# A change to a kernel

A Trainium2 kernel in raw Bass for eight cores. Each change is traced through the code before it is run; then its result is given, and at the end why.

## The inputs

From the reference program:

~~~python
kernel_name = 'mk_macaron_d1_jaxref_1024_153f2c'
def setup_inputs(seed: int = 0):
    np.random.seed(seed)
    _w = jnp.asarray
    def _L0_attn_setup():
        import jax, jax.numpy as jnp
        import numpy as np
        B, S, D = (4, 4096, 1024)
        C = 8.0
        key = jax.random.key(seed)
        k_x, k_wa, k_wx, k_ba, k_bx, k_lam = jax.random.split(key, 6)
        x = jax.random.normal(k_x, (B, S, D), dtype=jnp.float32)
        std = 1.0 / np.sqrt(D)
        Wa = jax.random.normal(k_wa, (D, D), dtype=jnp.float32) * std
        Wx = jax.random.normal(k_wx, (D, D), dtype=jnp.float32) * std
        ba = jax.random.normal(k_ba, (D,), dtype=jnp.float32) * 0.02
        bx = jax.random.normal(k_bx, (D,), dtype=jnp.float32) * 0.02
        u = jax.random.uniform(k_lam, (D,), dtype=jnp.float32, minval=0.9, maxval=0.999)
        Lam = -jnp.log(jnp.power(u, -1.0 / C) - 1.0)
        return {'x': x, 'Wa': Wa, 'Wx': Wx, 'ba': ba, 'bx': bx, 'Lam': Lam}
    _L0_attn_in = _L0_attn_setup()
    def _L0_ffn_setup():
        import jax, jax.numpy as jnp
        import numpy as np
        EPS = 1e-05
        def rmsnorm(x):
            return x * jax.lax.rsqrt(jnp.mean(x * x, axis=-1, keepdims=True) + EPS)
        def act_quant(x):
            scale = 127.0 / jnp.clip(jnp.max(jnp.abs(x), axis=-1, keepdims=True), 1e-05)
            q = jnp.clip(jnp.round(x * scale), -128.0, 127.0) / scale
            return x + jax.lax.stop_gradient(q - x)
        def weight_quant(w):
            scale = 1.0 / jnp.clip(jnp.mean(jnp.abs(w)), 1e-05)
            q = jnp.clip(jnp.round(w * scale), -1.0, 1.0) / scale
            return w + jax.lax.stop_gradient(q - w)
        def bitlinear(x, w, b):
            xq = act_quant(rmsnorm(x))
            wq = weight_quant(w)
            return jnp.einsum('bsd,fd->bsf', xq, wq) + b
        key = jax.random.key(seed)
        k0, k1, k2 = jax.random.split(key, 3)
        B, S, D, F = (2, 8192, 1024, 4096)
        x = jax.random.normal(k0, (B, S, D), dtype=jnp.float32)
        w1 = jax.random.normal(k1, (F, D), dtype=jnp.float32) * (1.0 / np.sqrt(D))
        b1 = jnp.zeros((F,), dtype=jnp.float32)
        w2 = jax.random.normal(k2, (D, F), dtype=jnp.float32) * (1.0 / np.sqrt(F))
        b2 = jnp.zeros((D,), dtype=jnp.float32)
        return {'x': x, 'w1': w1, 'b1': b1, 'w2': w2, 'b2': b2}
    _L0_ffn_in = _L0_ffn_setup()
    _d = {
        "L0_attn_x": _L0_attn_in["x"],
        "L0_attn_Wa": _L0_attn_in["Wa"],
        "L0_attn_Wx": _L0_attn_in["Wx"],
        "L0_attn_ba": _L0_attn_in["ba"],
        "L0_attn_bx": _L0_attn_in["bx"],
        "L0_attn_Lam": _L0_attn_in["Lam"],
        "L0_ffn_w1": _L0_ffn_in["w1"],
        "L0_ffn_b1": _L0_ffn_in["b1"],
        "L0_ffn_w2": _L0_ffn_in["w2"],
        "L0_ffn_b2": _L0_ffn_in["b2"],
    }
    _x0 = _d["L0_attn_x"]
    _d["L0_attn_x"] = jax.random.normal(jax.random.fold_in(jax.random.key(seed), 1), (16, 4096, 1024), dtype=_x0.dtype)
    del _x0
    return _d
~~~

## The kernel

This version passes the check below. Parts that the changes do not touch are left out, as marked.

~~~python
import numpy as np
import ml_dtypes
from contextlib import ExitStack
import concourse.bass as bass
import concourse.mybir as mybir
from concourse.bass_utils import run_bass_kernel_spmd
F32 = mybir.dt.float32
BF16 = mybir.dt.bfloat16
F16 = mybir.dt.float16
F8 = mybir.dt.float8e4
I8 = mybir.dt.int8
AF = mybir.ActivationFunctionType
ALU = mybir.AluOpType
AX = mybir.AxisListType
D = 1024
F = 4096
NCORES = 8
EPS = 1e-5
C_GRIF = 8.0
ENGINES = ("sync", "tensor", "vector", "scalar", "gpsimd")
class Sched:
    DONE = {"tensor": "sT", "vector": "sV", "scalar": "sS", "gpsimd": "sG"}
    def __init__(self, nc, semnames):
        self.nc = nc
        self.sems = {}
        self.count = {n: 0 for n in semnames}
        self.semnames = semnames
        self.q = {e: [] for e in ENGINES}
        self.entry = {}
    def make_sems(self, stack):
        for n in self.semnames:
            self.sems[n] = stack.enter_context(self.nc.semaphore(n))
    def fence(self, toks):
        self.entry = {e: list(toks) for e in ENGINES}
    def queue(self, eng, fn, sem, n, waits):
        waits = [w for w in list(waits) + self.entry.pop(eng, []) if w is not None]
        for s, v in waits:
            if v > self.count[s]:
                raise AssertionError(f"wait on future {s}: {v} > {self.count[s]}")
        self.q[eng].append((tuple(waits), fn, sem, n))
        self.count[sem] += n
        return (sem, self.count[sem])
    def put(self, eng, fn, waits=()):
        return self.queue(eng, fn, self.DONE[eng], 1, waits)
    def dma(self, sem, dst, src, waits=()):
        return self.queue("sync", lambda q: q.dma_start(dst, src), sem, 16, waits)
    def tok(self, sem):
        return (sem, self.count[sem])
    def flush(self, block):
# ... lines 50 to 53 left out
            def body(engine, ops=ops):
                passed = {}
                for waits, fn, sem, n in ops:
                    for s, v in waits:
                        if passed.get(s, 0) >= v:
                            continue
                        engine.wait_ge(self.sems[s], v)
                        passed[s] = v
                    fn(engine).then_inc(self.sems[sem], n)
            getattr(block, eng)(body)
        self.q = {e: [] for e in ENGINES}
def build_program(B_core=2, S_seq=4096):
    NTOK = B_core * S_seq
    GPERSEQ = S_seq // 128
    nc = bass.Bass("TRN2", target_bir_lowering=False)
    x_in = nc.dram_tensor("L0_attn_x", [B_core, S_seq, D], F32, kind="ExternalInput").ap()
    wa_in = nc.dram_tensor("L0_attn_Wa", [D, D], F32, kind="ExternalInput").ap()
    wx_in = nc.dram_tensor("L0_attn_Wx", [D, D], F32, kind="ExternalInput").ap()
    ba_in = nc.dram_tensor("L0_attn_ba", [D], F32, kind="ExternalInput").ap()
    bx_in = nc.dram_tensor("L0_attn_bx", [D], F32, kind="ExternalInput").ap()
    lam_in = nc.dram_tensor("L0_attn_Lam", [D], F32, kind="ExternalInput").ap()
    w1_in = nc.dram_tensor("L0_ffn_w1", [F, D], F32, kind="ExternalInput").ap()
    b1_in = nc.dram_tensor("L0_ffn_b1", [F], F32, kind="ExternalInput").ap()
    w2_in = nc.dram_tensor("L0_ffn_w2", [D, F], F32, kind="ExternalInput").ap()
    b2_in = nc.dram_tensor("L0_ffn_b2", [D], F32, kind="ExternalInput").ap()
    id_f_in = nc.dram_tensor("ident_f32", [128, 128], F32, kind="ExternalInput").ap()
    nc.dram_tensor("ident_f16", [128, 128], F16, kind="ExternalInput")
    id_b_in = nc.dram_tensor("ident_bf16", [128, 128], BF16, kind="ExternalInput").ap()
    y_out = nc.dram_tensor("y", [B_core, S_seq, D], F32, kind="ExternalOutput").ap()
    xs1 = nc.dram_tensor("xs1", [B_core, S_seq, D], F32, kind="Internal").ap()
    xs2 = nc.dram_tensor("xs2", [B_core, S_seq, D], F32, kind="Internal").ap()
    wg = nc.dram_tensor("wg", [8, 128, 2 * D], BF16, kind="Internal").ap()
    sch = Sched(nc, ["sC", "sW", "sLA", "sLB", "sOA", "sOB", "sGL", "sGO", "sWA", "sWB", "sWC",
                     "sT", "sV", "sS", "sG"]
                + [f"sR{i}" for i in range(34)] + [f"sH{i}" for i in range(6)])
    put, dma = sch.put, sch.dma
    def gtile(g):
        return g // GPERSEQ, (g % GPERSEQ) * 128
    with ExitStack() as top:
        sch.make_sems(top)
        sb = lambda name, shape, dt=F32: top.enter_context(nc.sbuf_tensor(name, shape, dt))
        w1T = sb("w1T", [128, 8 * F], F8)
        w2T = sb("w2T", [128, 32 * D], F8)
        ident_f = sb("ident_f", [128, 128])
        ident_b = sb("ident_b", [128, 128], BF16)
        nhalf = sb("nhalf", [128, 1])
        coef_h = sb("coef_h", [128, 8])
        ba_h = sb("ba_h", [128, 8])
        bx_h = sb("bx_h", [128, 8])
        carry = sb("carry", [128, 8])
        wM1 = sb("wM1", [128, 1])
        wM2h = sb("wM2h", [128, 1])
        sw1 = sb("sw1", [128, 1])
        sw2 = sb("sw2", [128, 1])
        def weights(early):
            NB = 26
            with ExitStack() as ph:
                psb = lambda n, shape, dt=F32: ph.enter_context(
                    nc.sbuf_tensor("p0" + n, shape, dt))
                ring = [psb(f"_ring{i}", [128, 1024]) for i in range(NB)]
                junk = psb("_junk", [128, 1024], BF16)
                t8 = [psb(f"_t8{i}", [128, 1024], I8) for i in range(4)]
                ones = psb("_ones", [128, 128])
                sums = psb("_sums", [128, 64])
                tot = psb("_tot", [128, 4])
                vec8 = [psb(f"_vec{i}", [8, 128]) for i in range(3)]
                pq = [ph.enter_context(nc.psum_tensor(f"p0_q{i}", [128, 1024], BF16))
                      for i in range(4)]
                pc = ph.enter_context(nc.psum_tensor("p0_c", [128, 512], F32))
                buf = [r[:] for r in ring]
                buf += [w2T[:, i * 4096:(i + 1) * 4096].bitcast(F32) for i in range(8)]
                put("vector", lambda v: v.memset(nhalf[:], -0.5))
                t_ones = put("vector", lambda v: v.memset(ones[:], 1.0))
                slot_free = [None] * len(buf)
                slot_load = [None] * len(buf)
                issued = [0]
                st = {}
                def load_to(i, src):
                    slot_load[i] = dma(f"sR{i}", buf[i], src, [slot_free[i], slot_load[i]])
                    return i, slot_load[i]
                def fetch(src):
                    i = issued[0] % NB
                    issued[0] += 1
                    return load_to(i, src) + (issued[0],)
                def abs_sum(i, ld, n):
                    if n % 2 == 0:
                        t = put("scalar", lambda s: s.activation(
                            junk[:], buf[i], AF.Abs, accum_out=sums[:, n:n + 1]),
                            waits=[ld, st.get("junk")])
                        st["junk"] = t
                    else:
                        t = put("vector", lambda v: v.tensor_reduce(
                            sums[:, n:n + 1], buf[i], axis=AX.X, op=ALU.add,
                            apply_absolute_value=True), waits=[ld])
                    slot_free[i] = t
                    st["sum" + t[0]] = t
                def mean(n0, sw, wm, deq, c):
                    a = put("vector", lambda v: v.reduce_sum(
                        tot[:, c:c + 1], sums[:, n0:n0 + 32], axis=AX.X),
                        waits=[st["sumsS"], st["sumsV"]])
                    a = put("tensor", lambda t: t.matmul(
                        pc[:, c:c + 1], ones[:], tot[:, c:c + 1], start=True, stop=True),
                        waits=[a, t_ones])
                    a = put("vector", lambda v: v.tensor_scalar(
                        tot[:, c + 2:c + 3], pc[:, c:c + 1], 1.0 / (F * D), EPS,
                        op0=ALU.mult, op1=ALU.max), waits=[a])
                    st["pc"] = a
                    t_s = put("vector", lambda v: v.reciprocal(sw[:], tot[:, c + 2:c + 3]),
                              waits=[a])
                    put("vector", lambda v: v.tensor_single_scalar(
                        wm[:], tot[:, c + 2:c + 3], deq, op=ALU.mult), waits=[a])
                    return t_s
                def ternary(i, ld, sw, t_s, n, dst, on_vector):
                    b = n % 4
                    t_q = put("vector", lambda v: v.tensor_single_scalar(
                        t8[b][:], buf[i], sw[:], op=ALU.mult),
                        waits=[ld, t_s, st.get("tmm%d" % b)])
                    slot_free[i] = t_q
                    words = t8[b][:].bitcast(BF16)
                    for k in range(4):
                        t_m = put("tensor", lambda t, k=k: t.transpose(
                            pq[b][:, k * 128:(k + 1) * 128],
                            words[:, k * 128:(k + 1) * 128], ident_b[:]),
                            waits=[t_q, t_c, st.get("tev%d" % b)] if k == 0 else [])
                    st["tmm%d" % b] = t_m
                    src = pq[b][:, 0:512].bitcast(I8).rearrange("p (k c i) -> p k i c", k=4, i=2)
                    out = dst.rearrange("p (k i) c -> p k i c", i=2)
                    if on_vector:
                        t_e = put("vector", lambda v: v.tensor_scalar(
                            out, src, 1.0, -1.0, op0=ALU.min, op1=ALU.max,
                            saturate=False), waits=[t_m])
                    else:
                        t_e = put("scalar", lambda s: s.activation(
                            out, src, AF.Sign, saturate=False), waits=[t_m])
                    st["tev%d" % b] = t_e
                w1r = w1T[:].rearrange("p (k f) -> p k f", k=8)
                w2r = w2T[:].rearrange("p (k d) -> p k d", k=32)
                def rows1(c):
                    return w1_in[c * 128:(c + 1) * 128, :]
                def rows2(c):
                    d, f = c // 4 * 128, c % 4 * 1024
                    return w2_in[d:d + 128, f:f + 1024]
                def dst1(c):
                    return w1r[:, :, c * 128:(c + 1) * 128]
                def dst2(c):
                    db, fq = c // 4, c % 4
                    return w2r[:, fq * 8:(fq + 1) * 8, db * 128:(db + 1) * 128]
                held = {}
                for c in range(32):
                    held[c] = load_to(NB + c, rows1(c)) if c < 8 else fetch(rows1(c))[:2]
                    abs_sum(*held[c], c)
                dma("sC", ident_f[:], id_f_in)
                dma("sC", ident_b[:], id_b_in)
                for i, vin in enumerate((lam_in, ba_in, bx_in)):
                    dma("sC", vec8[i][:], vin.rearrange("(c p) -> c p", p=128))
                t_c = sch.tok("sC")
                t_s1 = mean(0, sw1, wM1, 1.0 / 127.0, 0)
                n = 0
                held2 = {}
                for c in list(range(8, 32)) + list(range(8)):
                    ternary(*held[c], sw1, t_s1, n, dst1(c), n % 8 == 7)
                    held2[n] = fetch(rows2(n))
                    abs_sum(*held2[n][:2], 32 + n)
                    n += 1
                for i, (dst, mul) in enumerate(((coef_h, 1.0), (ba_h, 0.5), (bx_h, 0.5))):
                    t_v = put("tensor", lambda t, i=i: t.transpose(
                        pc[:, 8 + i * 8:16 + i * 8], vec8[i][:], ident_f[0:8, 0:8]),
                        waits=[t_c, st["pc"]])
                    t_v = put("vector", lambda v, i=i, dst=dst, mul=mul:
                              v.tensor_single_scalar(dst[:], pc[:, 8 + i * 8:16 + i * 8],
                                                     mul, op=ALU.mult), waits=[t_v])
                    st["pc"] = t_v
                    if i == 0:
                        t_l = t_v
                t_l = put("scalar", lambda s: s.activation(
                    coef_h[:], coef_h[:], AF.Exp, scale=-1.0), waits=[t_l])
                t_l = put("scalar", lambda s: s.activation(
                    coef_h[:], coef_h[:], AF.Ln, bias=1.0), waits=[t_l])
                put("vector", lambda v: v.tensor_single_scalar(
                    coef_h[:], coef_h[:], -0.5 * C_GRIF, op=ALU.mult), waits=[t_l])
                early()
                t_s2 = mean(32, sw2, wM2h, 0.5 / 127.0, 1)
                late = [c for c in range(32) if issued[0] - held2[c][2] < NB]
                again = [c for c in range(32) if c not in late]
                for c in late:
                    ternary(*held2[c][:2], sw2, t_s2, n, dst2(c), n % 3 == 2)
                    n += 1
                    if again:
                        e = again.pop(0)
                        held2[e] = fetch(rows2(e))
                        late.append(e)
            return [sch.tok(s) for s in ("sT", "sV", "sS")]
        def plan():
            n_tiles = NTOK // 128
            n1 = n3 = 0
            slots = []
            while n3 < n_tiles:
                i = len(slots)
                due = n1 < n_tiles and 1 + 3 * (n1 // 2) - (n1 % 2 == 0) <= i
                if not due and n3 < n_tiles and i >= 5 + 3 * (n3 // 2) + 6 and n3 < n1:
                    slots.append((3, n3))
                    n3 += 1
                elif n1 < n_tiles:
                    slots.append((1, n1))
                    n1 += 1
                else:
                    slots.append(None)
            return slots
        def stream_phase():
            NX = 4
            NW = 3
            TW = 256
            NG = NTOK // TW
            PERSEQ = S_seq // TW
            slots = plan()
            tiles = [s for s in slots if s is not None]
            tile_at = {}
            for j, s in enumerate(slots):
                if s is not None:
                    tile_at[j] = len(tile_at)
            with ExitStack() as ph:
                psb = lambda n, shape, dt=F32: ph.enter_context(nc.sbuf_tensor(n, shape, dt))
                b2c = psb("f_b2c", [128, D])
                xb = [psb(f"f_xb{i}", [128, D]) for i in range(NX)]
                xc = psb("f_xc", [128, D])
                q1 = psb("f_q1", [128, D], I8)
                q1T = [psb(f"f_q1T{i}", [128, D], F16) for i in range(2)]
                bnb = psb("f_bnb", [128, 12])
                cols = [psb(f"f_col{i}", [128, 32]) for i in range(3)]
                aux = [ph.enter_context(nc.psum_tensor(f"aux{i}", [128, 512], F32))
                       for i in range(2)]
                with nc.Block("stream") as blk:
                    T = [dict() for _ in tiles]
                    G = [dict() for _ in range(NG)]
# ... lines 288 to 293 left out
                    def tile(j):
                        return tile_at.get(j)
                    def before(n, k):
                        return T[n - k] if n >= k else {}
                    def next_aux():
                        i = aux_n[0] % 2
                        aux_n[0] += 1
                        return i
                    def col(n, i, w=1):
                        return cols[n % 3][:, i:i + w]
                    MEAN, VAR, MX1, S1, VV, KK, C1, GM, MX2, S2, SQ, MS, RS, C2 = (
                        0, 1, 2, 3, 4, 5, 6, 8, 12, 13, 14, 16, 17, 18)
                    def load(n):
                        kind, m = tiles[n]
                        waits = [before(n, NX).get("stored"), before(n, 2).get("load")]
                        if kind == 3:
                            waits.append(G[m // 2]["stored"])
                        b, r = gtile(m)
                        T[n]["load"] = dma("sLA" if n % 2 == 0 else "sLB", xb[n % NX][:],
                                           (x_in if kind == 1 else xs2)[b, r:r + 128, :], waits)
                    def stats(n):
                        tj = T[n]
                        x = xb[n % NX]
                        prev3 = before(n, 3)
                        put("vector", lambda v: v.bn_stats(bnb[:, 0:6], x[:, 0:512]),
                            waits=[tj["load"], before(n, 1).get("mv")])
                        a = put("vector", lambda v: v.bn_stats(bnb[:, 6:12], x[:, 512:1024]))
                        mv = put("vector", lambda v: v.bn_aggr(col(n, MEAN, 2), bnb[:]),
                                 waits=[a, prev3.get("out"), prev3.get("c2"), prev3.get("q2")])
                        tj["mv"] = mv
                        tj["xc"] = put("vector", lambda v: v.tensor_single_scalar(
                            xc[:], x[:], col(n, MEAN), op=ALU.subtract),
                            waits=[mv, before(n, 1).get("q1")])
                        tj["xb2"] = put("gpsimd", lambda g: g.tensor_tensor(
                            x[:], x[:], b2c[:], op=ALU.add), waits=tok_b2 + [tj["xc"]])
                    def quant1(n):
                        tj = T[n]
                        mx = put("vector", lambda v: v.reduce_max(
                            col(n, MX1), xc[:], axis=AX.X, apply_absolute_value=True),
                            waits=[tj["xc"]])
                        a = put("vector", lambda v: v.tensor_scalar(
                            col(n, S1), col(n, MX1), 1e-10, 1.0 / 127.0,
                            op0=ALU.max, op1=ALU.mult), waits=[mx])
                        s1 = put("vector", lambda v: v.reciprocal(col(n, S1), col(n, S1)),
                                 waits=[a])
                        tj["q1"] = put("scalar", lambda s: s.activation(
                            q1[:], xc[:], AF.Copy, scale=col(n, S1)),
                            waits=[s1, before(n, 1).get("t1")])
                        a = put("gpsimd", lambda g: g.tensor_scalar(
                            col(n, VV), col(n, VAR), 1.0 + EPS, EPS * EPS,
                            op0=ALU.mult, op1=ALU.add), waits=[tj["mv"]])
                        a = put("gpsimd", lambda g: g.tensor_tensor(
                            col(n, KK), col(n, VV), nhalf[:], op=ALU.pow), waits=[a])
                        a = put("gpsimd", lambda g: g.tensor_scalar(
                            col(n, C1), col(n, MX1), col(n, KK), EPS,
                            op0=ALU.mult, op1=ALU.max), waits=[a, mx])
                        tj["c1"] = put("gpsimd", lambda g: g.tensor_tensor(
                            col(n, C1), col(n, C1), wM1[:], op=ALU.mult), waits=[a])
                    def transp(src, blocks, dst, waits_pe, waits_act):
                        i = next_aux()
                        words = src.bitcast(BF16)
                        out = aux[i][:].bitcast(BF16)
                        for c in range(blocks):
                            a = put("tensor", lambda t, c=c: t.transpose(
                                out[:, c * 128:(c + 1) * 128],
                                words[:, c * 128:(c + 1) * 128], ident_b[:]),
                                waits=(waits_pe + aux_free[i]) if c == 0 else [])
                        pair = out[:, 0:blocks * 128].bitcast(I8).rearrange(
                            "p (c t i) -> p c i t", t=128, i=2)
# ... lines 363 to 367 left out
                    def t1(n):
                        T[n]["t1"], T[n]["q1T"] = transp(
                            q1[:], 4, q1T[n % 2][:], [T[n]["q1"]], [before(n, 2).get("mm1")])
                    def mm1(n, p):
                        tj = T[n]
                        i = p % 2
# ... lines 374 to 382 left out
                        tj["mm1"] = a
                    def evict1(n, p):
                        tj = T[n]
                        prev = before(n, 1)
                        i = p % 2
                        sl = slice(p * 1024, (p + 1) * 1024)
                        ev = put("vector", lambda v: v.scalar_tensor_tensor(
                            hg[:, sl], pm[i][:], col(n, C1), b1c[:, sl],
                            op0=ALU.mult, op1=ALU.add),
                            waits=[tj["mm1"], tj["c1"], prev.get("q2"), prev.get("sq"), tok_b1])
                        pm_free[i] = ev
                        tj["gelu%d" % p] = put("scalar", lambda s: s.activation(
                            hg[:, sl], hg[:, sl], AF.Gelu), waits=[ev])
                    def gmax(n, p):
                        sl = slice(p * 1024, (p + 1) * 1024)
                        T[n]["gm"] = put("vector", lambda v: v.reduce_max(
                            col(n, GM + p), hg[:, sl], axis=AX.X, apply_absolute_value=True),
                            waits=[T[n]["gelu%d" % p]])
                    def square(n, hf):
                        tj = T[n]
                        sl = slice(hf * 2048, (hf + 1) * 2048)
                        tj["sq"] = put("scalar", lambda s: s.activation(
                            sqj[:], hg[:, sl], AF.Square, accum_out=col(n, SQ + hf)),
                            waits=[tj["gelu%d" % (2 * hf + 1)], tj.get("sq"),
                                   before(n, 1).get("sq")])
                    def scale2(n):
                        tj = T[n]
                        mx = put("vector", lambda v: v.reduce_max(
                            col(n, MX2), col(n, GM, 4), axis=AX.X), waits=[tj["gm"]])
                        a = put("vector", lambda v: v.tensor_scalar(
                            col(n, S2), col(n, MX2), 1e-5 * EPS ** 0.5, 1.0 / 127.0,
                            op0=ALU.max, op1=ALU.mult), waits=[mx])
                        tj["s2"] = put("vector", lambda v: v.reciprocal(
                            col(n, S2), col(n, S2)), waits=[a])
                        tj["mx2"] = mx
                    def quant2(n, p):
                        sl = slice(p * 1024, (p + 1) * 1024)
                        T[n]["q2"] = put("vector", lambda v: v.tensor_single_scalar(
                            q2[:, sl], hg[:, sl], col(n, S2), op=ALU.mult),
                            waits=[T[n]["s2"], before(n, 1).get("t2")])
                    def scale2b(n):
                        tj = T[n]
                        a = put("gpsimd", lambda g: g.tensor_tensor(
                            col(n, MS), col(n, SQ), col(n, SQ + 1), op=ALU.add),
                            waits=[tj["sq"]])
                        a = put("gpsimd", lambda g: g.tensor_scalar(
                            col(n, MS), col(n, MS), 1.0 / F, EPS, op0=ALU.mult, op1=ALU.add),
# ... lines 430 to 432 left out
                        a = put("gpsimd", lambda g: g.tensor_scalar(
                            col(n, C2), col(n, MX2), col(n, RS), EPS,
                            op0=ALU.mult, op1=ALU.max), waits=[a, tj["mx2"]])
                        tj["c2"] = put("gpsimd", lambda g: g.tensor_tensor(
                            col(n, C2), col(n, C2), wM2h[:], op=ALU.mult), waits=[a])
                    def t2(n, g):
                        T[n]["t2"], T[n]["q2T%d" % g] = transp(
                            q2[:, g * 2048:(g + 1) * 2048], 8,
                            q2T[:, g * 2048:(g + 1) * 2048],
                            [T[n]["q2"]], [before(n, 1).get("mm2")])
# ... lines 443 to 469 left out
                            done1[m] = tj["stored"]
                    gate_prep = {}
                    def g_before(t):
                        return G[t - 1] if t >= 1 else gate_prep
                    def gate_fetch(u):
                        src, c = (wa_in, wx_in)[u // 8], u % 8
                        gate_prep["load%d" % u] = dma(
                            "sH%d" % (u % 6), raw[u % 6], src[c * 128:(c + 1) * 128, :],
                            [gate_prep.get("load%d" % (u - 6)), gate_prep.get("cast%d" % (u - 6))])
                    def gate_piece(u):
                        i = next_aux()
                        h = u % 2
                        a = put("vector", lambda v: v.tensor_copy(half16[h], raw[u % 6]),
                                waits=[gate_prep["load%d" % u], gate_prep.get("tr%d" % (u - 2))])
                        gate_prep["cast%d" % u] = a
                        out = aux[i][:].bitcast(BF16)
                        for k in range(8):
                            b = put("tensor", lambda t, k=k: t.transpose(
                                out[:, k * 128:(k + 1) * 128],
                                half16[h][:, k * 128:(k + 1) * 128], ident_b[:]),
                                waits=[a] + aux_free[i] if k == 0 else [])
                        gate_prep["tr%d" % u] = b
                        e = put("scalar", lambda s: s.copy(staged[h], out),
                                waits=[b, gate_prep.get("wg%d" % (u - 2))])
                        aux_free[i] = [e]
                        gate_prep["wg%d" % u] = dma(
                            "sWA" if h == 0 else "sWB",
                            wg[u % 8, :, u // 8 * D:(u // 8 + 1) * D], staged[h],
                            [e, gate_prep.get("wg%d" % (u - 2))])
                        gate_prep["scan0"] = gate_prep["scan1"] = a
                        gate_prep["gates"] = b
                        if u + 6 < 16:
                            gate_fetch(u + 6)
                    def g_rows(ap, t):
                        b, r = gtile(2 * t)
                        return ap[b, r:r + TW, :].rearrange("(m p) d -> p m d", p=128)
                    def g_load(t):
                        waits = [done1[2 * t], done1[2 * t + 1], g_before(t).get("load")]
                        if t >= 2:
                            waits.append(G[t - 2]["stored"])
                        G[t]["load"] = dma("sGL", xg[t % 2][:].rearrange("p (m d) -> p m d", m=2),
                                           g_rows(xs1, t), waits)
                    wg_load = [None] * NW
                    wg_free = [None] * NW
                    def g_weights(t, c):
                        i = (8 * t + c) % NW
                        wg_load[i] = dma(("sWA", "sWB", "sWC")[i], gw[i][:], wg[c],
                                         [wg_free[i], wg_load[i], gate_prep["wg14"],
                                          gate_prep["wg15"]])
                    def g_stats(t, m):
# ... lines 520 to 522 left out
                        put("vector", lambda v: v.bn_stats(gbn[:, o:o + 6], x[:, 0:512]),
                            waits=[G[t]["load"], g_before(t).get("mv%d" % m)])
                        a = put("vector", lambda v: v.bn_stats(gbn[:, o + 6:o + 12],
                                                               x[:, 512:1024]))
# ... lines 527 to 533 left out
                    def g_norm(t, m):
                        x = xg[t % 2][:, m * D:(m + 1) * D]
                        cl = gcol[m]
                        last = G[t].get("tin0") if m == 1 else g_before(t).get("tin1")
                        G[t]["xn%d" % m] = put("vector", lambda v: v.tensor_scalar(
                            xn[:], x, cl[:, 0:1], cl[:, 3:4],
                            op0=ALU.subtract, op1=ALU.mult),
                            waits=[G[t]["rs%d" % m], last])
                    def g_tr_in(t, m, h):
                        i = next_aux()
                        for c in range(4):
                            k = h * 4 + c
                            a = put("tensor", lambda q, c=c, k=k: q.transpose(
                                aux[i][:, c * 128:(c + 1) * 128],
                                xn[:, k * 128:(k + 1) * 128], ident_f[:]),
                                waits=[G[t]["xn%d" % m]] + aux_free[i] if c == 0 else [])
                        G[t]["tin%d" % m] = a
                        src = aux[i][:].rearrange("p (k w) -> p k w", k=4)
# ... lines 552 to 588 left out
                    def half(h):
                        return slice(h * 4 * TW, (h + 1) * 4 * TW)
                    def g_decay(t, h):
                        for c in range(4 * h, 4 * h + 4):
                            sl = slice(c * TW, (c + 1) * TW)
                            a = put("scalar", lambda s, sl=sl, c=c: s.activation(
                                ar[:, sl], ar[:, sl], AF.Exp, scale=coef_h[:, c:c + 1],
                                bias=coef_h[:, c:c + 1]), waits=[G[t]["bi%d" % h]])
                        G[t]["a%d" % h] = a
                    def g_root(t, h):
                        last = G[t].get("b0") if h == 1 else g_before(t).get("b1")
                        a = put("scalar", lambda s: s.activation(
                            sq[:], ar[:, half(h)], AF.Square),
                            waits=[G[t]["a%d" % h], last, gate_prep["wg14"], gate_prep["wg15"]])
                        G[t]["s%d" % h] = put("scalar", lambda s: s.activation(
                            sq[:], sq[:], AF.Sqrt, scale=-0.25, bias=0.25), waits=[a])
                    def g_gated(t, h):
                        G[t]["p%d" % h] = put("vector", lambda v: v.scalar_tensor_tensor(
                            bi[:, half(h)], bi[:, half(h)], 1.0, xnT[:, half(h)],
                            op0=ALU.add, op1=ALU.mult),
                            waits=[G[t]["bi%d" % h], G[t]["xnT%d" % h]])
# ... lines 610 to 626 left out
                    def g_tr_out(t, m, h):
                        i = next_aux()
                        for c in range(4):
                            o = (h * 4 + c) * TW + m * 128
                            a = put("tensor", lambda q, c=c, o=o: q.transpose(
                                aux[i][:, c * 128:(c + 1) * 128],
                                xnT[:, o:o + 128], ident_f[:]),
                                waits=[G[t]["scan%d" % h]] + aux_free[i] if c == 0 else [])
                        G[t]["tout%d" % h] = a
                        o = m * D + h * 512
                        x = xg[t % 2]
                        e = put("vector", lambda v: v.tensor_tensor(
                            x[:, o:o + 512], aux[i][:], x[:, o:o + 512], op=ALU.add),
                            waits=[a, G[t]["xn%d" % m]])
                        aux_free[i] = [e]
                        G[t]["added"] = e
                    def g_store(t):
                        G[t]["stored"] = dma("sGO", g_rows(xs2, t),
                                             xg[t % 2][:].rearrange("p (m d) -> p m d", m=2),
                                             [G[t]["added"], g_before(t).get("stored")])
                    def recur(j, at):
                        if j < 4 and at >= 0:
                            gate_piece(4 * j + at)
                        if j == 4 and at == 0:
                            for c in range(NW):
                                g_weights(0, c)
                        if j < 2:
                            return
                        t, stage = (j - 5) // 3, (j - 5) % 3
                        live = 0 <= t < NG
                        if stage == 0:
                            if at in (0, 1) and 1 <= t <= NG:
                                g_tr_out(t - 1, at, 1)
                                if at == 1:
                                    g_store(t - 1)
                            if live and at == 2:
                                g_tr_in(t, 0, 0)
                                g_tr_in(t, 0, 1)
                                g_norm(t, 1)
                            if live and at == 3:
                                g_tr_in(t, 1, 0)
                                g_tr_in(t, 1, 1)
                            if at == 3 and t + 1 < NG:
                                g_load(t + 1)
                        elif stage == 1:
                            if live and at >= 0:
                                for c in ((0, 1, 2), (3, 4, 5), (6, 7), ())[at]:
                                    g_gate(t, c)
                            if live and at == 1:
                                g_gated(t, 0)
                                g_decay(t, 0)
                                g_root(t, 0)
                            if at in (0, 1) and t + 1 < NG:
                                g_stats(t + 1, at)
                            if at == 2 and t + 1 < NG:
                                g_norm(t + 1, 0)
                            if live and at == 2:
                                g_scan(t, 0)
                        elif live:
                            if at == -1:
                                g_decay(t, 1)
                                g_gated(t, 1)
                            if at == 0:
                                g_root(t, 1)
                            if at == 1:
                                g_scan(t, 1)
                            if at == 2:
                                g_tr_out(t, 0, 0)
                                g_tr_out(t, 1, 0)
                    def ahead(j):
                        if tile(j) is not None:
                            load(tile(j))
                    def early():
                        ahead(0)
                        ahead(1)
                        dma("sC", b2c[:], bass.AP(b2_in.tensor, 0, [[0, 128], [1, D]]))
                        tok_b2.append(put("gpsimd", lambda g: g.tensor_single_scalar(
                            b2c[:], b2c[:], 0.5, op=ALU.mult), waits=[sch.tok("sC")]))
                        stats(0)
                        quant1(0)
                        t1(0)
                    sch.fence(weights(early))
                    b1c = psb("f_b1c", [128, F])
                    hg = psb("f_h", [128, F])
                    sqj = psb("f_sqj", [128, 2048], BF16)
                    q2 = psb("f_q2", [128, F], I8)
                    q2T = psb("f_q2T", [128, F], F16)
                    xg = [psb(f"g_xg{i}", [128, 2 * D]) for i in range(2)]
                    xn = psb("g_xn", [128, D])
                    xnT = psb("g_xnT", [128, 8 * TW])
                    xnB = psb("g_xnB", [128, 8 * TW], BF16)
                    ar = psb("g_ar", [128, 8 * TW])
# ... lines 719 to 722 left out
                    gcol = [psb(f"g_col{i}", [128, 8]) for i in range(2)]
                    pm = [ph.enter_context(nc.psum_tensor(f"f_pm{i}", [128, 1024], F32))
                          for i in range(2)]
                    po = ph.enter_context(nc.psum_tensor("f_po", [128, 1024], F32))
                    xnT_r = xnT[:].rearrange("p (k w) -> p k w", k=8)
                    xnB_r = xnB[:].rearrange("p (k w) -> p k w", k=8)
                    raw = [r[:, i * D:(i + 1) * D] for r in (xnT, ar, bi) for i in range(2)]
                    half16 = [xnB[:, i * D:(i + 1) * D] for i in range(2)]
                    staged = [sq[:].bitcast(BF16)[:, i * D:(i + 1) * D] for i in range(2)]
                    dma("sC", b1c[:], bass.AP(b1_in.tensor, 0, [[0, 128], [1, F]]))
                    tok_b1 = sch.tok("sC")
                    for u in range(len(raw)):
                        gate_fetch(u)
                    for j in range(len(slots) + 1):
                        cur, nxt, pre = tile(j), tile(j + 1), tile(j - 1)
                        ahead(j + 2)
                        if cur is not None:
                            mm1(cur, 0)
                            evict1(cur, 0)
                        if nxt is not None:
# ... lines 743 to 788 left out
        with nc.Block("fin") as blk:
            @blk.sync
            def _(q):
                for s in ("sOA", "sOB", "sGO"):
                    q.wait_ge(sch.sems[s], sch.count[s])
                q.nop()
    return nc
_NC_CACHE = {}
def _get_nc(B_core, S_seq):
    key = (B_core, S_seq)
    if key not in _NC_CACHE:
        _NC_CACHE[key] = build_program(B_core, S_seq)
    return _NC_CACHE[key]
def kernel(L0_attn_x, L0_attn_Wa, L0_attn_Wx, L0_attn_ba, L0_attn_bx, L0_attn_Lam,
           L0_ffn_w1, L0_ffn_b1, L0_ffn_w2, L0_ffn_b2):
    x = np.ascontiguousarray(np.asarray(L0_attn_x, dtype=np.float32))
    B, S, _ = x.shape
# ... lines 806 to 830 left out
~~~

## The check

Each version is built for the chip and then run in the instruction-level simulator with its race detector on. The run must end, and the outputs must be finite and agree with the reference within bounds. A version can fail by a data race, a semaphore race, a deadlock, NaN or inf, wrong values, a read of memory that it has not written, or a refusal by the build. The simulator fills memory that was never written with NaN and refuses most reads of bytes that still belong to an earlier tile.

## Change 1, to the kernel above

~~~diff
--- before.py
+++ after.py
@@ -85,7 +85,7 @@
     wg = nc.dram_tensor("wg", [8, 128, 2 * D], BF16, kind="Internal").ap()
     sch = Sched(nc, ["sC", "sW", "sLA", "sLB", "sOA", "sOB", "sGL", "sGO", "sWA", "sWB", "sWC",
                      "sT", "sV", "sS", "sG"]
-                + [f"sR{i}" for i in range(34)] + [f"sH{i}" for i in range(6)])
+                + [f"sR{i}" for i in range(32)] + [f"sH{i}" for i in range(6)])
     put, dma = sch.put, sch.dma
     def gtile(g):
         return g // GPERSEQ, (g % GPERSEQ) * 128
@@ -105,8 +105,9 @@
         wM2h = sb("wM2h", [128, 1])
         sw1 = sb("sw1", [128, 1])
         sw2 = sb("sw2", [128, 1])
-        def weights(early):
-            NB = 26
+        def weights(spare, begin, early):
+            NB = 22
+            LAG = 6
             with ExitStack() as ph:
                 psb = lambda n, shape, dt=F32: ph.enter_context(
                     nc.sbuf_tensor("p0" + n, shape, dt))
@@ -122,6 +123,7 @@
                 pc = ph.enter_context(nc.psum_tensor("p0_c", [128, 512], F32))
                 buf = [r[:] for r in ring]
                 buf += [w2T[:, i * 4096:(i + 1) * 4096].bitcast(F32) for i in range(8)]
+                buf += spare
                 put("vector", lambda v: v.memset(nhalf[:], -0.5))
                 t_ones = put("vector", lambda v: v.memset(ones[:], 1.0))
                 slot_free = [None] * len(buf)
@@ -163,7 +165,7 @@
                     put("vector", lambda v: v.tensor_single_scalar(
                         wm[:], tot[:, c + 2:c + 3], deq, op=ALU.mult), waits=[a])
                     return t_s
-                def ternary(i, ld, sw, t_s, n, dst, on_vector):
+                def rounded(i, ld, sw, t_s, n):
                     b = n % 4
                     t_q = put("vector", lambda v: v.tensor_single_scalar(
                         t8[b][:], buf[i], sw[:], op=ALU.mult),
@@ -176,15 +178,17 @@
                             words[:, k * 128:(k + 1) * 128], ident_b[:]),
                             waits=[t_q, t_c, st.get("tev%d" % b)] if k == 0 else [])
                     st["tmm%d" % b] = t_m
+                def clipped(n, dst, on_vector):
+                    b = n % 4
                     src = pq[b][:, 0:512].bitcast(I8).rearrange("p (k c i) -> p k i c", k=4, i=2)
                     out = dst.rearrange("p (k i) c -> p k i c", i=2)
                     if on_vector:
                         t_e = put("vector", lambda v: v.tensor_scalar(
                             out, src, 1.0, -1.0, op0=ALU.min, op1=ALU.max,
-                            saturate=False), waits=[t_m])
+                            saturate=False), waits=[st["tmm%d" % b]])
                     else:
                         t_e = put("scalar", lambda s: s.activation(
-                            out, src, AF.Sign, saturate=False), waits=[t_m])
+                            out, src, AF.Sign, saturate=False), waits=[st["tmm%d" % b]])
                     st["tev%d" % b] = t_e
                 w1r = w1T[:].rearrange("p (k f) -> p k f", k=8)
                 w2r = w2T[:].rearrange("p (k d) -> p k d", k=32)
@@ -200,7 +204,7 @@
                     return w2r[:, fq * 8:(fq + 1) * 8, db * 128:(db + 1) * 128]
                 held = {}
                 for c in range(32):
-                    held[c] = load_to(NB + c, rows1(c)) if c < 8 else fetch(rows1(c))[:2]
+                    held[c] = load_to(NB + c, rows1(c)) if c < 10 else fetch(rows1(c))[:2]
                     abs_sum(*held[c], c)
                 dma("sC", ident_f[:], id_f_in)
                 dma("sC", ident_b[:], id_b_in)
@@ -208,13 +212,18 @@
                     dma("sC", vec8[i][:], vin.rearrange("(c p) -> c p", p=128))
                 t_c = sch.tok("sC")
                 t_s1 = mean(0, sw1, wM1, 1.0 / 127.0, 0)
-                n = 0
                 held2 = {}
-                for c in list(range(8, 32)) + list(range(8)):
-                    ternary(*held[c], sw1, t_s1, n, dst1(c), n % 8 == 7)
-                    held2[n] = fetch(rows2(n))
-                    abs_sum(*held2[n][:2], 32 + n)
-                    n += 1
+                order1 = list(range(10, 32)) + list(range(10))
+                for n in range(32 + LAG):
+                    if n < 32:
+                        rounded(*held[order1[n]], sw1, t_s1, n)
+                        held2[n] = fetch(rows2(n))
+                    if n == 2:
+                        begin()
+                    if 2 <= n < 34:
+                        clipped(n - 2, dst1(order1[n - 2]), n % 8 == 7)
+                    if n >= LAG:
+                        abs_sum(*held2[n - LAG][:2], 32 + n - LAG)
                 for i, (dst, mul) in enumerate(((coef_h, 1.0), (ba_h, 0.5), (bx_h, 0.5))):
                     t_v = put("tensor", lambda t, i=i: t.transpose(
                         pc[:, 8 + i * 8:16 + i * 8], vec8[i][:], ident_f[0:8, 0:8]),
@@ -233,15 +242,16 @@
                     coef_h[:], coef_h[:], -0.5 * C_GRIF, op=ALU.mult), waits=[t_l])
                 early()
                 t_s2 = mean(32, sw2, wM2h, 0.5 / 127.0, 1)
-                late = [c for c in range(32) if issued[0] - held2[c][2] < NB]
-                again = [c for c in range(32) if c not in late]
-                for c in late:
-                    ternary(*held2[c][:2], sw2, t_s2, n, dst2(c), n % 3 == 2)
-                    n += 1
-                    if again:
-                        e = again.pop(0)
-                        held2[e] = fetch(rows2(e))
-                        late.append(e)
+                order2 = [c for c in range(32) if issued[0] - held2[c][2] < NB]
+                again = [c for c in range(32) if c not in order2]
+                order2 += again
+                for n in range(32 + 2):
+                    if n < 32:
+                        rounded(*held2[order2[n]][:2], sw2, t_s2, 32 + n)
+                    if n >= 2:
+                        clipped(30 + n, dst2(order2[n - 2]), n % 4 == 3)
+                    if n < len(again):
+                        held2[again[n]] = fetch(rows2(again[n]))
             return [sch.tok(s) for s in ("sT", "sV", "sS")]
         def plan():
             n_tiles = NTOK // 128
@@ -273,6 +283,7 @@
                     tile_at[j] = len(tile_at)
             with ExitStack() as ph:
                 psb = lambda n, shape, dt=F32: ph.enter_context(nc.sbuf_tensor(n, shape, dt))
+                b1c = psb("f_b1c", [128, F])
                 b2c = psb("f_b2c", [128, D])
                 xb = [psb(f"f_xb{i}", [128, D]) for i in range(NX)]
                 xc = psb("f_xc", [128, D])
@@ -389,7 +400,7 @@
                         ev = put("vector", lambda v: v.scalar_tensor_tensor(
                             hg[:, sl], pm[i][:], col(n, C1), b1c[:, sl],
                             op0=ALU.mult, op1=ALU.add),
-                            waits=[tj["mm1"], tj["c1"], prev.get("q2"), prev.get("sq"), tok_b1])
+                            waits=[tj["mm1"], tj["c1"], prev.get("q2"), prev.get("sq")] + tok_b2)
                         pm_free[i] = ev
                         tj["gelu%d" % p] = put("scalar", lambda s: s.activation(
                             hg[:, sl], hg[:, sl], AF.Gelu), waits=[ev])
@@ -476,12 +487,16 @@
                         gate_prep["load%d" % u] = dma(
                             "sH%d" % (u % 6), raw[u % 6], src[c * 128:(c + 1) * 128, :],
                             [gate_prep.get("load%d" % (u - 6)), gate_prep.get("cast%d" % (u - 6))])
+                    def gate_cast(u):
+                        if u < 16:
+                            gate_prep["cast%d" % u] = put("vector", lambda v: v.tensor_copy(
+                                half16[u % 2], raw[u % 6]),
+                                waits=[gate_prep["load%d" % u], gate_prep.get("tr%d" % (u - 2))])
                     def gate_piece(u):
+                        gate_cast(u + 1)
                         i = next_aux()
                         h = u % 2
-                        a = put("vector", lambda v: v.tensor_copy(half16[h], raw[u % 6]),
-                                waits=[gate_prep["load%d" % u], gate_prep.get("tr%d" % (u - 2))])
-                        gate_prep["cast%d" % u] = a
+                        a = gate_prep["cast%d" % u]
                         out = aux[i][:].bitcast(BF16)
                         for k in range(8):
                             b = put("tensor", lambda t, k=k: t.transpose(
@@ -645,9 +660,11 @@
                                              xg[t % 2][:].rearrange("p (m d) -> p m d", m=2),
                                              [G[t]["added"], g_before(t).get("stored")])
                     def recur(j, at):
-                        if j < 4 and at >= 0:
-                            gate_piece(4 * j + at)
-                        if j == 4 and at == 0:
+                        if j == 1 and at == -1:
+                            gate_cast(0)
+                        if 1 <= j < 5 and at >= 0:
+                            gate_piece(4 * (j - 1) + at)
+                        if j == 5 and at == 0:
                             for c in range(NW):
                                 g_weights(0, c)
                         if j < 2:
@@ -696,17 +713,18 @@
                     def ahead(j):
                         if tile(j) is not None:
                             load(tile(j))
-                    def early():
+                    def begin():
                         ahead(0)
                         ahead(1)
-                        dma("sC", b2c[:], bass.AP(b2_in.tensor, 0, [[0, 128], [1, D]]))
+                        dma("sW", b1c[:], bass.AP(b1_in.tensor, 0, [[0, 128], [1, F]]))
+                        dma("sW", b2c[:], bass.AP(b2_in.tensor, 0, [[0, 128], [1, D]]))
+                    def early():
                         tok_b2.append(put("gpsimd", lambda g: g.tensor_single_scalar(
-                            b2c[:], b2c[:], 0.5, op=ALU.mult), waits=[sch.tok("sC")]))
+                            b2c[:], b2c[:], 0.5, op=ALU.mult), waits=[sch.tok("sW")]))
                         stats(0)
                         quant1(0)
                         t1(0)
-                    sch.fence(weights(early))
-                    b1c = psb("f_b1c", [128, F])
+                    sch.fence(weights([xb[2][:], xb[3][:]], begin, early))
                     hg = psb("f_h", [128, F])
                     sqj = psb("f_sqj", [128, 2048], BF16)
                     q2 = psb("f_q2", [128, F], I8)
@@ -729,8 +747,6 @@
                     raw = [r[:, i * D:(i + 1) * D] for r in (xnT, ar, bi) for i in range(2)]
                     half16 = [xnB[:, i * D:(i + 1) * D] for i in range(2)]
                     staged = [sq[:].bitcast(BF16)[:, i * D:(i + 1) * D] for i in range(2)]
-                    dma("sC", b1c[:], bass.AP(b1_in.tensor, 0, [[0, 128], [1, F]]))
-                    tok_b1 = sch.tok("sC")
                     for u in range(len(raw)):
                         gate_fetch(u)
                     for j in range(len(slots) + 1):
~~~

### Trace

1. The hunks, in order.
- Semaphores `sR0..sR31` instead of 34.
- `weights(spare, begin, early)`, `NB = 22`, `LAG = 6`.
- `buf += spare`: slots 30, 31 are `xb[2]`, `xb[3]`.
- `ternary` split into `rounded` (writes `t8[b]`, `pq[b]`) and `clipped` (reads `pq[b]`, waits on `st["tmm%d" % b]`).
- First ten w1 chunks go to slots `NB + c`.
- w1 loop: `rounded` and `fetch` at n, `begin()` at n=2, `clipped(n - 2)`, `abs_sum` at n-6.
- w2 loop: `order2`, `again`, `clipped(30 + n)`.
- `b1c` allocated before the weights phase.
- `evict1` waits on `tok_b2`, no longer `tok_b1`.
- `gate_cast` split out, run one piece ahead.
- `recur`: pieces at j=1..4, `g_weights(0, c)` at j=5.
- `begin` loads tiles 0, 1 and `b1c`, `b2c` on `sW`; `early` waits on `sW`.
- The late `b1c` DMA and `tok_b1` are removed.

2. Counts and space. `buf` holds 22 + 8 + 2 = 32 slots, matching `sR0..sR31`; c<10 gives slots 22..31. Weights phase: the ring loses 4 × 4096 = 16384 bytes per partition, `b1c` adds 4096 × 4 = 16384, net zero. The stream phase holds the same tensors as before, though their addresses relative to the freed ring move; step 8 takes that up.

3. w1 loop. Chunks 10..31 occupy slots 0..21, so `issued` is 22. At n, `fetch` takes slot (22+n) % 22 = n % 22. For n=0..21 `rounded` has just read chunk 10+n from slot n and set `slot_free[n] = t_q`, on which `load_to` waits. The earlier `abs_sum` of that chunk precedes `t_s1`, which `t_q` waits on. For n=22..31 the slot is 0..9, holding w2 chunk n-22. Was it read first? Its `abs_sum` was queued at iteration n-16 and set `slot_free`. At n=22 slot 0 waits on the scalar token from iteration 6; at n=31 slot 9 waits on the vector token from iteration 15. Conversely, `abs_sum` of chunk 16 at n=22 reads slot 16, which is not refetched in this loop.

4. The lag of `clipped`. `rounded(n)` and `clipped(n-2)` use b = n%4 and (n-2)%4. `clipped(n-2)` reads `st["tmm"]` of its b, set at iteration n-2 and overwritten only at n+2, so the token is the right one. The transposes of `rounded(n)` wait on `tev` of b, set by `clipped(n-4)` at iteration n-2. `t8[b]` reuse waits on `tmm` from n-4. `clipped` covers indices 0..31 (n=2..33), `abs_sum` columns 32..63 (n=6..37). Each `pq` is [128, 1024] bf16, 2 KiB, one bank, so the PE and the evicting engine meet on a bank only through these waits. All waits point to tokens already queued, so no cycle forms.

5. w2 loop. After the first loop `issued` = 54 and `held2[c][2]` = 23+c. The test 54-23-c < 22 gives c > 9: chunks 10..31 resident (10..21 in slots 10..21, 22..31 in slots 0..9), `again` = 0..9. `order2 += again` leaves `again` intact with length 10. At n=0..9 `rounded` reads chunk 10+n in slot 10+n, then `fetch` takes (54+n) % 22 = 10+n, the slot just freed. Those refetched chunks are read at n=22..31 through the updated `held2`. The index continues: `rounded(32+n)` has b = n%4, `clipped(30+n)` has b = (n-2)%4, matching chunk `order2[n-2]`. At n=0, `tev0` is from `clipped(28)` of the w1 loop.

6. `w2T` aliasing. Slots 22..29 are `w2T` bytes holding w1 chunks 0..7, read by vector `t_q` at n=22..29. `clipped` writes `w2T` only after a `tmm` that follows a w2 `t_q`, which waits on `t_s2`, a later `sV` count. Those reads are therefore complete.

7. `spare`. `xb[2]`, `xb[3]` receive chunks 8, 9, read by `abs_sum` and by `rounded` at n=30, 31. Does `early` touch them? `stats(0)`, `quant1(0)`, `t1(0)` use `xb[0]`, `xc`, `q1`, `q1T[0]`. The next writes are `load(2)` and `load(3)` on sync; their own waits (`before(n, NX)` is `{}`) do not cover the weight reads. The fence does: `sch.fence` sets `entry` to the final `sT`, `sV`, `sS` tokens, popped by the first sync instruction after it, `gate_fetch(0)`. The sync sequencer passes that wait before issuing anything later.

8. Removed block. The `b1c` DMA formerly took the sync fence entry; `gate_fetch(0)` takes it now, and its target `xnT` may overlie ring memory. Is every DMA into the ring complete by then? Each load is read by a `rounded` or `abs_sum` that waits on it, the last at n=31. `tok_b1` was printed only in `evict1`; a use in left-out lines cannot be seen.

9. `sW` and `tok_b2`. Two DMAs raise `sW` to 32; `sch.tok("sW")` in `early` is ("sW", 32), the full count. The Trainium skill, DMA: Bandwidth & Descriptors, warns that a partial count on a shared semaphore can be met early; here only the total is awaited. No other printed use of `sW` exists. The gpsimd multiply follows both loads, so `evict1` waiting on `tok_b2` has `b1c` landed. `tok_b2` is filled by `early` before any `evict1`. `begin` at n=2 calls `load(0)`, `load(1)` with empty waits on `sLA`, `sLB`; `b1c` now sits outside the ring scope, so nothing else occupies it. `sC` ends at 80, awaited only as `t_c`.

10. Gate pieces. `recur(1, -1)` casts u=0; the main loop is left out, but the branch `if at == -1: g_decay(t, 1)` shows that -1 is passed, ahead of at=0. `gate_piece(u)` first casts u+1 into `half16[(u+1) % 2]`, waiting on `load(u+1)` and `tr(u-1)`, the last reader of that half. u=0: `load1` from the first six fetches, `tr-1` is None. u=5: `load6` was issued in piece 0. u=15: `gate_cast(16)` does nothing. `gate_fetch(u+6)` waits on `cast(u)`, present. After piece 15, `scan0`/`scan1` = `cast15` and `gates` = `tr15`, the last of each.

11. Later schedule. Pieces end at (j=4, at=3) with u=15. Who reuses `xnT`, `xnB`, `ar`, `bi`, `sq` first? At j=2, 3, 4, t=-1 is not live; only `g_load(0)`, `g_stats(0, ·)` and `g_norm(0, 0)` run, on `xg`, `gbn`, `gcol`, `xn`; `g_before(0).get("tin1")` is None. `g_tr_in(0, …)` comes at j=5, at=2, after all pieces, so `gate_prep` holds final tokens. `g_weights(0, c)` at (5, 0) finds `wg14`, `wg15` and precedes `g_gate` at j=6. On `sWA`, `wg_load` waits on `wg14` before adding 16, so counts do not mix. The waits inside `g_tr_in`, `g_gate` and `transp` are left out.

12. Aux rotation. Pieces now share `aux` with `t1`/`t2` at j=1..4; each first transpose waits on `aux_free[i]` and the piece resets it to its copy `e`. No new operand type appears: `gate_cast` is the same SBUF copy.

13. Weighing. No printed line shows a race, stale read, wrong index or cycle. The riskiest new access is the reuse of `xb[2]`, `xb[3]` as weight slots, closed by `sch.fence(weights([xb[2][:], xb[3][:]], begin, early))`, consumed at `gate_fetch(0)`. Residual doubt lies in the unprinted main loop and gate functions. The version should pass.

Verdict before the run: it passes the check (chance of passing: 85 in 100).

### Result

The version passed the check. It also gave the right result on a Trainium2 chip.

## Why change 1 passed

A near version failed with a semaphore race:

~~~text
SemaphoreRace: SP (I-93) increments semaphore 100:sC from 80 to 96 and is not ordered after PE (I-1852)'s wait for it >= 80, which can be met by SP (I-77) (incremented it to 16), SP (I-78) (incremented it to 32), SP (I-79) (incremented it to 48), SP (I-80) (incremented it to 64), SP (I-81) (incremented it to 80) and also by SP (I-78) (incremented it to 32), SP (I-79) (incremented it to 48), SP (I-80) (incremented it to 64), SP (I-81) (incremented it to 80) and this update: on hardware the wait may pass after either.
~~~

From that version to this one:

~~~diff
--- before.py
+++ after.py
@@ -717,9 +717,9 @@
                         ahead(0)
                         ahead(1)
-                        dma("sC", b1c[:], bass.AP(b1_in.tensor, 0, [[0, 128], [1, F]]))
-                        dma("sC", b2c[:], bass.AP(b2_in.tensor, 0, [[0, 128], [1, D]]))
+                        dma("sW", b1c[:], bass.AP(b1_in.tensor, 0, [[0, 128], [1, F]]))
+                        dma("sW", b2c[:], bass.AP(b2_in.tensor, 0, [[0, 128], [1, D]]))
                     def early():
                         tok_b2.append(put("gpsimd", lambda g: g.tensor_single_scalar(
-                            b2c[:], b2c[:], 0.5, op=ALU.mult), waits=[sch.tok("sC")]))
+                            b2c[:], b2c[:], 0.5, op=ALU.mult), waits=[sch.tok("sW")]))
                         stats(0)
                         quant1(0)
~~~

The fragile place is `begin()`, which now issues the `b1c` and `b2c` loads at `n == 2`. The lines that hold it are the two `dma("sW", …)` calls and `sch.tok("sW")` in `early`. `sC` stays at 80 from five DMAs (`ident_f`, `ident_b`, three `vec8`), and `sW` is awaited only at its total, 32.

The near version put both loads on `sC`. SP (I-93) is the `b1c` load: it is the first `sC` DMA queued after the five, so it raises `sC` from 80 to 96. PE (I-1852) is the wait on `t_c` before the first transpose of `rounded(0)`; `flush` drops PE's later waits on `sC` at 80 as already passed. At `n == 2` sync has waited only on the `sR` counts of its own earlier loads and on `t_q` of n=0..2, where `st.get("tmm%d" % b)` is still None, so nothing puts that load after the PE wait or after the five increments that the wait counts.

The rule comes from the message: an increment that a wait does not count but that could help satisfy it must be ordered after that wait or after the increments that the wait counts. The Trainium skill, DMA: Bandwidth & Descriptors, agrees: a later DMA's early completions can fill a shared count before an earlier DMA has landed. The second set in the message leaves out I-77, the `ident_f` load; by the same count the DMA still unfinished could be `ident_b`, which that transpose reads (no chip run of the near version is shown).

The original kernel also had `dma("sC", b2c[:], …)`, but in `early`, after the whole w1 loop. By its fetch at n=6, sync had waited on `t_q` of n=4, which waits on `tmm0`, which follows the PE wait on `t_c`.

The trace in hindsight. Step 9 decided it: "`sC` ends at 80, awaited only as `t_c`", with `sW` awaited at 32. It did not say that sync at `n == 2` is ordered neither after the PE wait nor after the five increments it counts, which is why the separate semaphore is needed. Step 13 ranked the `xb[2]`, `xb[3]` reuse as riskiest, while the near version broke on `sC`. Some steps rested on left-out lines: step 8 (no other use of `tok_b1`), step 10 (`recur(1, -1)` called before at=0), and steps 11 and 12 (waits in `g_tr_in`, `g_gate`, `transp`). The clean build and run settle those doubts for the check, and the chip run gave the right result.

To carry over. When a change moves a DMA earlier and it shares a semaphore with other DMAs, list every wait on that semaphore at a lower count. For each one, check that the issuing queue has already passed a token that follows that wait or the increments that it counts.
